# A change to a kernel

A Trainium2 kernel in raw Bass. Each change is traced through the code before it is run; then its result is given, and at the end why.

## The inputs

The reference program's inputs, by name, type and shape:

~~~text
x: float32 [2, 1024, 256]
ctx_1024: float32 [2, 154, 256]
mask_SxS_bc0: bool [1024, 1024]
L0_xattn_Wq: float32 [256, 256]
L0_xattn_Wk: float32 [256, 256]
L0_xattn_Wv: float32 [256, 256]
L0_xattn_hist_W: float32 [256, 512]
L0_xattn_hist_b: float32 [512]
L0_xattn_hist_ln_g: float32 [512]
L0_xattn_hist_ln_b: float32 [512]
L0_xattn_ctx_W1: float32 [512, 128]
L0_xattn_ctx_b1: float32 [128]
L0_xattn_ctx_W2: float32 [128, 1]
L0_xattn_ctx_b2: float32 [1]
L0_xattn_kg_W1: float32 [512, 256]
L0_xattn_kg_b1: float32 [256]
L0_xattn_kg_ln_g: float32 [256]
L0_xattn_kg_ln_b: float32 [256]
L0_xattn_kg_W2: float32 [256, 144]
L0_xattn_kg_b2: float32 [144]
L0_xattn_proj_W: float32 [256, 256]
L0_xattn_proj_b: float32 [256]
L0_ffn_norm_w: float32 [256]
L0_ffn_w_macro: float32 [4, 256]
L0_ffn_w_micro: float32 [4, 2, 256]
L0_ffn_w1: float32 [8, 512, 256]
L0_ffn_w2: float32 [8, 256, 512]
~~~

## The kernel

This version passes the check below. Parts that the changes do not touch are left out, as marked.

~~~python
from contextlib import ExitStack
import concourse.bass as bass
from concourse import mybir
ALU = mybir.AluOpType
ACT = mybir.ActivationFunctionType
F32 = mybir.dt.float32
F32R = mybir.dt.float32r
BF16 = mybir.dt.bfloat16
X = mybir.AxisListType.X
P = 128
B, T, D = 2, 1024, 256
H, HD = 16, 16
# ... lines 13 to 15 left out
LPAD, RPAD = 3, 1
W = LPAD + T + RPAD
TAPS = 9
# ... lines 19 to 21 left out
NU = 2 * B
GH = 4
NG = NU * UH // GH
QB = 512
# ... lines 26 to 59 left out
HALF_SLOTS = 5
# ... lines 61 to 70 left out
def build(nc, x, ctxT, hist_W, ctx_W1, kg_W1, kg_W2, Wq, Wk, Wv, proj_W, vecs, wrT, w1T, w2T, mask, out,
          debug=None):
    kern_d = nc.dram_tensor("kern_scratch", (B, H * TAPS), F32, kind="Internal").ap()
    qs_d = nc.dram_tensor("q_parts_scratch", (2, NU, P, 3, T), F32, kind="Internal").ap()
    ks_d = nc.dram_tensor("k_parts_scratch", (2, NU, P, W), F32, kind="Internal").ap()
    ao_d = nc.dram_tensor("attn_scratch", (B * T, D), F32, kind="Internal").ap()
    qk_d = nc.dram_tensor("general_qk_scratch", (2, NU * P, W), F32, kind="Internal").ap()
    v_d = nc.dram_tensor("general_v_scratch", (B * H, P, TB, HD), F32, kind="Internal").ap()
    oh_d = nc.dram_tensor("general_out_scratch", (B * H, P, TB, HD), F32, kind="Internal").ap()
    x1_d = nc.dram_tensor("residual_scratch", (B * T, D), F32, kind="Internal").ap()
    xdisp_d, ydisp_d = ([nc.dram_tensor(f"{n}_sorted{b}", (NTILE * P, D), F32, kind="Internal").ap() for b in range(B)]
                        for n in ("x", "y"))
    with ExitStack() as whole:
# ... lines 84 to 92 left out
        with ExitStack() as two:
# ... lines 94 to 116 left out
            with nc.Else():
                block2(nc, sem, ident, qT, kT, vaug, vaug_t, kerP, consts, khi, klo, K, qs_d, ks_d, ao_d)
        if debug and debug("b2", locals()):
            return
        block3(nc, sem, ident, vkeep, x, ao_d, x1_d, xdisp_d, ydisp_d, proj_W, wrT, w1T, w2T, out)
def block1(nc, sem, ident, ones, vkeep, const_ready, vkeep_in, qT, kT, vaug, vaug_t, kerP,
           consts, khi, klo, K, xdisp_d, ks_d, kern_d, x, ctxT, hist_W, ctx_W1, kg_W1, kg_W2, Wq, Wk, Wv, vecs, mask, mask_flag):
    identb, mask_q, mask_k, first_neg, sumsel = consts
    with ExitStack() as ctx:
# ... lines 126 to 160 left out
        banks = [ctx.enter_context(nc.psum_tensor(f"work{i}", [P, 512], F32)) for i in range(4)]
# ... lines 162 to 178 left out
        before = [0, 12, 16, 20, 24, 28, 32, 36]
# ... lines 180 to 184 left out
        def _(sp):
# ... lines 186 to 201 left out
            for part, t in enumerate((khi, klo)):
# ... lines 203 to 209 left out
            for u in range(NU):
                b, half = divmod(u, 2)
                row = kern_d[b:b + 1, half * UH * TAPS:(half + 1) * UH * TAPS]
# ... lines 213 to 218 left out
        def _(pool):
# ... lines 220 to 256 left out
            nc.gpsimd.tensor_tensor(klo[:], kT[:, 0, :], khi[:].bitcast(F32), ALU.subtract).then_inc(khilo_ready, 1)
        @block.tensor
        def _(pe):
            pe.wait_ge(const_ready, 2)
            done = [0]
            def take():
                i = done[0]
                done[0] += 1
                bank = banks[i % 4]
# ... lines 266 to 268 left out
                if item[0] == "xT":
                    _, c, n = item
                    pe.wait_ge(xn_ready, 4 * n + 4)
                    for k in range(4):
                        last = nc.tensor.transpose(bank[:, k * P:(k + 1) * P],
                                                   x_sb[:, 4 * n + k, c * P:(c + 1) * P], ident[:])
                elif item[0] == "qk":
                    _, which, u, blk = item
                    b, half = divmod(u, 2)
# ... lines 278 to 280 left out
                    t0 = b * T + blk * QB
                    for c in range(DC):
                        last = nc.tensor.matmul(bank[:], (wq, wk)[which][:, c, half * P:(half + 1) * P],
                                                xnT[:, c, t0:t0 + QB], start=(c == 0), stop=(c == DC - 1))
                else:
                    t = item[1]
                    for c in range(DC):
                        last = nc.tensor.matmul(bank[:, 0:D], xnT[:, c, t * P:(t + 1) * P], wv[:, c, :],
# ... lines 289 to 325 left out
            for t in range(NCT):
                b, part = divmod(t, 2)
# ... lines 328 to 331 left out
            for c in range(CW // P):
                for t in range(NCT):
                    b, part = divmod(t, 2)
# ... lines 335 to 357 left out
        def _(act):
            done = [0]
            def take():
                i = done[0]
                done[0] += 1
                bank, item = banks[i % 4], ring[i]
                act.wait_ge(work_full, i + 1)
                if item[0] == "xT":
                    _, c, n = item
                    ins = nc.scalar.copy(xnT[:, c, n * 512:(n + 1) * 512], bank[:])
                elif item[0] == "qk":
# ... lines 369 to 371 left out
                    dst = (qT, kT)[which][:, u, LPAD + blk * QB:LPAD + (blk + 1) * QB]
                    ins = nc.scalar.mul(dst, bank[:], HD ** -0.5 if which == 0 else 1.0)
                else:
                    t = item[1]
                    ins = nc.scalar.copy(vaug_t[:, t, :, 0:HD], bank[:, 0:D].rearrange("p (h d) -> p h d", d=HD))
# ... lines 377 to 395 left out
            nc.scalar.copy(ccT[:], cbank[3][:, 0:CW // P * B].rearrange("p (c b) -> p c b", b=B)).then_inc(ctx_act, 1)
# ... lines 397 to 403 left out
            nc.scalar.copy(kgT[:], cbank[1][:, 0:DC * B].rearrange("p (c b) -> p c b", b=B)).then_inc(ctx_act, 1)
# ... lines 405 to 408 left out
        def _(dve):
            s = Steps(dve, dve_steps)
            def compare_mask(a, b_):
                for t in range(a, b_):
# ... lines 413 to 427 left out
            for t in range(NT):
                nc.vector.tensor_scalar(x_sb[:, t, :], x_sb[:, t, :], mv[:, t, 0:1], rstd[:, t:t + 1],
                                        ALU.subtract, ALU.mult).then_inc(xn_ready, 1)
# ... lines 431 to 443 left out
            for t in range(NCT):
                s.mark(nc.vector.tensor_scalar(eh[:, t, :], eh[:, t, :], emv[:, t, 0:1], erstd[:, t:t + 1],
                                               ALU.subtract, ALU.mult))
# ... lines 447 to 472 left out
            nc.vector.tensor_tensor(awr[:], scores, aws[:, 0:B].unsqueeze(2).to_broadcast([1, B, 2 * S2]),
                                    ALU.subtract).then_inc(ctx_dve, 1)
# ... lines 475 to 492 left out
            s.link(nc.vector.tensor_scalar(kg[:], kg[:], ks[:, 0:1], kstats[:, 7:8], ALU.subtract, ALU.mult))
# ... lines 494 to 499 left out
            nc.vector.tensor_tensor(kp[:], kp[:], ks[:, 0:H].unsqueeze(2).to_broadcast([B, H, TAPS]),
                                    ALU.subtract).then_inc(ctx_dve, 1)
            dve.wait_ge(ctx_act, 9)
            s.link(nc.vector.tensor_reduce(ks[:, 0:H], kp[:], X, ALU.add))
            s.link(nc.vector.reciprocal(ks[:, H:2 * H], ks[:, 0:H]))
            nc.vector.tensor_tensor(kp[:], kp[:], ks[:, H:2 * H].unsqueeze(2).to_broadcast([B, H, TAPS]),
                                    ALU.mult).then_inc(ctx_dve, 1)
            dve.wait_ge(vrow_in, 16)
            nc.vector.tensor_copy(vkeep[:], vrow[:, 0:NKEEP]).then_inc(vkeep_in, 1)
def newton(nc, s, r, v):
    with ExitStack() as c:
        t = c.enter_context(nc.sbuf_tensor(f"newton{s.n}", [r.shape[0], r.shape[1]], F32))
        s.link(nc.vector.tensor_tensor(t[:], r, r, ALU.mult))
        s.link(nc.vector.tensor_tensor(t[:], t[:], v, ALU.mult))
        s.link(nc.vector.tensor_scalar(t[:], t[:], -0.5, 1.5, ALU.mult, ALU.add))
        s.link(nc.vector.tensor_tensor(r, r, t[:], ALU.mult))
def block2(nc, sem, ident, qT, kT, vaug, vaug_t, kerP, consts, khi, klo, K, qs_d, ks_d, ao_d):
    identb, mask_q, mask_k, first_neg, sumsel = consts
    with ExitStack() as ctx:
        def sb(name, shape, dt=F32):
            return ctx.enter_context(nc.sbuf_tensor(name, shape, dt))
        Q1 = sb("Q1", [MROW + 1, 2 * GH, T], F32R)
        Q2 = sb("Q2", [MROW, 2, GH, QB], F32R)
        qf = sb("qf", [P, 3, QB])
        q1a, q2a, q2b = (sb(n, [P, QB]) for n in ("q1a", "q2a", "q2b"))
        qhi, qlo = (sb(n, [P, 3, QB], F32R) for n in ("qhi", "qlo"))
        pa = sb("pa", [P, QB])
        dprod = sb("dprod", [P, 2, T])
        d01 = sb("d01", [P, 2, TB, UH])
        mx = sb("mx", [P, GH, TB + (T - QB) // P])
        nm = sb("nm", [P, GH, TB])
        mrow = sb("mrow", [GH * TB, P])
        e01 = sb("e01", [P, 2, 2, TB, GH])
        esum = sb("esum", [P, 2, TB, GH])
        vprev = sb("vprev", [P, TB, GH, HD])
        own = sb("own", [P, 2, TB, GH, HD])
        Pt = sb("Pt", [P, 2, GH, QB])
        oT = sb("oT", [P, 2, QB])
# ... lines 538 to 543 stand in the diff
        dve_steps, pool_steps = sem("dve_steps2"), sem("pool_steps2")
        taps_done = sem("taps_done")
        qhi_ready, qlo_ready = sem("qhi_ready"), sem("qlo_ready")
        khilo_ready = sem("khilo_ready")
        dprod_ready = sem("dprod_ready")
        qhi_out, qlo_out, k_out = sem("qhi_out"), sem("qlo_out"), sem("k_out")
        kq1_in = [sem(f"kq1_in{i}") for i in range(2 * GH)]
        q2_in = [sem(f"q2_in{i}") for i in range(2)]
        ring_full, ring_free = sem("ring_full"), sem("ring_free")
        nm_ready, mrow_in = sem("nm_ready"), sem("mrow_in")
        dless_ready, e01_ready = sem("dless_ready"), sem("e01_ready")
        vprev_in, own_ready = sem("vprev_in"), sem("own_ready")
        s_full, p_ready, pv_done = sem("s_full"), sem("p_ready"), sem("pv_done")
        o_ready = sem("o_ready")
        ao_ready, ao_out = sem("ao_ready"), [sem(f"ao_out{i}") for i in range(2)]
        def ucol(t, u, t0, shift):
            return t[:, u, LPAD + t0 + shift:LPAD + t0 + shift + QB]
        def stage_ring(g):
            out = []
            nxt = g + 1
            if nxt < NG:
                if nxt % 2 == 0 and g >= 0:
                    out.append((0, ("diag", nxt // 2)))
                first = FIRST_MAX if g >= 0 else 0
                per = -(-len(CHUNKS) // (LAST_MAX + 1 - FIRST_MAX)) if g >= 0 else len(CHUNKS)
                for n, c in enumerate(CHUNKS):
                    out.append((first + n // per, ("max", nxt, c)))
                if g < 0:
                    out.append((0, ("diag", nxt // 2)))
                out.append((NI if g < 0 else LAST_MAX + 1, ("turn_m", nxt)))
            if g >= 0:
                out.append((7, ("out", g, 0)))
            if g >= 1:
                out.append((3, ("out", g - 1, 1)))
            return sorted(out, key=lambda a: a[0])
        rings = {g: stage_ring(g) for g in range(-1, NG + 1)}
        rings[NG] = [(0, ("out", NG - 1, 1))]
        def stage_items(g, slot):
# ... lines 582 to 597 stand in the diff
                    sp.dma_start(ks_d[1, u], klo[:].bitcast(F32)).then_inc(k_out, 16)
            def load_kq1(g):
                u, h0 = g // 2, GH * (g % 2)
                if g >= 2:
                    sp.wait_ge(pv_done, NI * (g - 1))
                    sp.wait_ge(s_full, 2 * NI * (g - 1))
                if u:
                    sp.wait_ge(k_out, 32 * u)
                sp.wait_ge(qhi_out, 32 * (u + 1))
                for h in range(GH):
                    slot, r = GH * (g % 2) + h, HD * (h0 + h)
                    if u:
                        load_keys(sp, K, ks_d, u, h0 + h, slot, kq1_in[slot])
                    for part in range(2):
                        sp.dma_start(Q1[part * KROWS:(part + 1) * KROWS, slot, :].bitcast(F32),
                                     qs_d[0, u, r:r + HD]).then_inc(kq1_in[slot], 16)
            def load_q2(g, qb):
                u, h0 = g // 2, GH * (g % 2)
                if g >= 1:
                    sp.wait_ge(s_full, 2 * (NI * (g - 1) + (QB // P if qb == 0 else NI)))
                sp.wait_ge(qlo_out, 32 * (u + 1))
                for h in range(GH):
                    r = HD * (h0 + h)
                    for part in range(2):
                        sp.dma_start(Q2[part * KROWS:(part + 1) * KROWS, qb, h, :].bitcast(F32),
                                     qs_d[1, u, r:r + HD, :, qb * QB:(qb + 1) * QB]).then_inc(q2_in[qb], 16)
            def load_vprev(g):
                b, h0 = g // 4, GH * (g % 4)
                if g >= 1:
                    sp.wait_ge(own_ready, 3 * g)
                for k in range(TB):
                    sp.dma_start(vprev[1:P, k, :, :],
                                 vaug_t[0:P - 1, b * TB + k, h0:h0 + GH, 0:HD]).then_inc(vprev_in, 16)
                    sp.dma_start(vprev[0:1, k, :, :],
                                 vaug_t[P - 1:P, b * TB + max(k - 1, 0), h0:h0 + GH, 0:HD]).then_inc(vprev_in, 16)
            def place_max(g):
                sp.wait_ge(ring_free, ring_index[("turn_m", g)] + 1)
                s0 = GH * (g % 2)
                sp.dma_start(Q1[MROW:MROW + 1, s0:s0 + GH, :].bitcast(F32), mrow[:]).then_inc(mrow_in, 16)
            def write_ao(g, qb):
                n = 2 * g + qb
                sp.wait_ge(ao_ready, n + 1)
                b, h0 = g // 4, GH * (g % 4)
# ... lines 641 to 649 stand in the diff
            load_vprev(0)
            place_max(0)
            for g in range(NG):
                if g + 1 < NG and g >= 1:
                    load_kq1(g + 1)
                if g >= 1:
                    write_ao(g - 1, 1)
                if g + 1 < NG:
# ... lines 658 to 671 stand in the diff
            for done in ao_out:
                sp.wait_ge(done, 16 * NG)
        @block.gpsimd
        def _(pool):
            s = Steps(pool, pool_steps)
            def prepare(u):
                if u:
                    if u > 1:
                        pool.wait_ge(k_out, 32 * (u - 1))
                    nc.gpsimd.tensor_copy(khi[:], kT[:, u, :]).then_inc(khilo_ready, 1)
                    pool.wait_ge(khilo_ready, 2 * u - 1)
                    nc.gpsimd.tensor_tensor(klo[:], kT[:, u, :], khi[:].bitcast(F32),
                                            ALU.subtract).then_inc(khilo_ready, 1)
                if u:
                    pool.wait_ge(ring_full, ring_index[("diag", u - 1)] + 1)
# ... lines 687 to 694 stand in the diff
                        s.link(nc.gpsimd.tensor_tensor(dp, dp, pa[:], ALU.add))
                        s.link(nc.gpsimd.tensor_tensor(pa[:], terms[2][0], ucol(kT, u, t0, terms[2][1]), ALU.mult))
                        nc.gpsimd.tensor_tensor(dp, dp, pa[:], ALU.add).then_inc(dprod_ready, 1)
                        pool.wait_ge(dprod_ready, 2 * (2 * u + half) + kind + 1)
            def own_terms(g):
                b, h0, w = g // 4, GH * (g % 4), g % 2
                pool.wait_ge(e01_ready, g + 1)
                if g >= 2:
                    pool.wait_ge(ao_ready, 2 * (g - 1))
                e = [e01[:, w, k, :, :].unsqueeze(3).to_broadcast([P, TB, GH, HD]) for k in range(2)]
                nc.gpsimd.tensor_tensor(esum[:, w], e01[:, w, 0], e01[:, w, 1], ALU.add).then_inc(own_ready, 1)
                s.mark(nc.gpsimd.tensor_tensor(own[:, w], vaug_t[:, b * TB:(b + 1) * TB, h0:h0 + GH, 0:HD], e[0],
                                               ALU.mult))
                pool.wait_ge(vprev_in, 16 * 2 * TB * (g + 1))
                nc.gpsimd.tensor_tensor(vprev[:], vprev[:], e[1], ALU.mult).then_inc(own_ready, 1)
                pool.wait_ge(own_ready, 3 * g + 2)
                pool.wait_ge(pool_steps, s.n)
                nc.gpsimd.tensor_tensor(own[:, w], own[:, w], vprev[:], ALU.add).then_inc(own_ready, 1)
            prepare(0)
            own_terms(0)
            for g in range(NG):
                if g % 2 == 0 and g // 2 + 1 < NU:
                    prepare(g // 2 + 1)
                if g + 1 < NG:
                    own_terms(g + 1)
        @block.scalar
        def _(act):
# ... lines 722 to 729 stand in the diff
                off = max(0, kt * P - qb * QB)
                act.wait_ge(s_full, 2 * n + pair + 1)
                if n >= 2:
                    act.wait_ge(pv_done, n - 1)
                nc.scalar.activation(Pt[:, n % 2, 2 * pair:2 * pair + 2, off:QB], spair[pair][:, :, off:QB],
                                     ACT.Exp).then_inc(p_ready, 1)
            def turn_out(g, qb):
                act.wait_ge(pv_done, g * NI + (QB // P if qb == 0 else NI))
                if g >= 1:
                    act.wait_ge(ring_full, ring_index[("out", g - 1, qb)] + 1)
                nc.scalar.copy(oT[:, qb, :], pv[qb][:]).then_inc(o_ready, 1)
            def own_exps(g):
                act.wait_ge(dless_ready, g + 1)
                nc.scalar.activation(e01[:, g % 2], e01[:, g % 2], ACT.Exp).then_inc(e01_ready, 1)
            round_q(0)
            round_q(1)
            own_exps(0)
            for g in range(NG):
                for i in range(NI):
                    for pair in range(2):
                        exps(g, i, pair)
                    if i == 1 and g >= 1:
                        turn_out(g - 1, 1)
                    if i == 5:
                        turn_out(g, 0)
                    if g % 2 == 0 and g // 2 + 1 < NU and i in (HALF_SLOTS - 2, 2 * HALF_SLOTS - 2):
                        round_q(2 * (g // 2 + 1) + i // HALF_SLOTS)
                if g + 1 < NG:
                    own_exps(g + 1)
            turn_out(NG - 1, 1)
        @block.tensor
# ... lines 761 to 769 stand in the diff
                    for kind in range(2):
                        for k in range(TB):
                            col = (kind * TB + k) * UH
                            last = nc.tensor.matmul(bank[:, col:col + UH], dprod[:, kind, k * P:(k + 1) * P],
                                                    sumsel[:], start=True, stop=True)
                elif it[0] == "max":
                    _, g, (h, qt, c) = it
                    slot = GH * (g % 2) + h
                    if (qt, c) == (0, 0):
                        pe.wait_ge(kq1_in[slot], 64 * (g // 2) + 32)
                    lo, hi = c * QB, min((c + 1) * QB, (qt + 1) * P)
                    ma, mb = max(qt * P - 2, lo), hi
                    masked = mb > ma
                    last = nc.tensor.matmul(bank[:, 0:hi - lo], Q1[0:MROW, slot, qt * P:(qt + 1) * P],
                                            K[0:MROW, slot, lo:hi], start=True, stop=not masked)
                    if masked:
                        o = ma - (qt * P - 2)
                        last = nc.tensor.matmul(bank[:, ma - lo:mb - lo], identb[:], mask_q[:, o:o + mb - ma],
                                                start=False, stop=True)
                elif it[0] == "turn_m":
                    g = it[1]
                    pe.wait_ge(nm_ready, g + 1)
                    last = nc.tensor.transpose(bank[0:GH * TB, 0:P], nm[:].rearrange("p h t -> p (h t)"), ident[:])
                else:
                    _, g, qb = it
                    pe.wait_ge(o_ready, 2 * g + qb + 1)
                    for k in range(4):
                        last = nc.tensor.transpose(bank[:, k * P:(k + 1) * P], oT[:, qb, k * P:(k + 1) * P], ident[:])
                last.then_inc(ring_full, 1)
            def scores(g, i, pair, ring_between):
                n = g * NI + i
                qb, kt = ITEMS[i]
                q0, q1 = max(kt * P, qb * QB), (qb + 1) * QB
                if n >= 1:
                    pe.wait_ge(p_ready, 2 * (n - 1) + pair + 1)
                if i == 0:
                    pe.wait_ge(mrow_in, 16 * (g + 1))
                if kt == 0:
                    pe.wait_ge(q2_in[qb], 128 * (g + 1))
                ma, mb = max(kt * P, q0), min(kt * P + P + 2, q1)
                masked = mb > ma
                for j in range(2):
# ... lines 812 to 815 left out
                    bank = spair[pair][:, j, :]
                    o = q0 - qb * QB
                    keys = slice(kt * P, (kt + 1) * P)
                    nc.tensor.matmul(bank[:, o:QB], K[:, slot, keys], Q1[:, slot, q0:q1], start=True, stop=False)
                    last = nc.tensor.matmul(bank[:, o:QB], K[0:MROW, slot, keys], Q2[:, qb, h, o:QB],
                                            start=False, stop=not masked)
                    if masked:
                        a, b_ = ma - qb * QB, mb - qb * QB
                        last = nc.tensor.matmul(bank[:, a:b_], identb[:], mask_k[:, ma - kt * P:mb - kt * P],
                                                start=False, stop=True)
                last.then_inc(s_full, 1)
            def weigh(g, i):
                n = g * NI + i
                qb, kt = ITEMS[i]
                off = max(0, kt * P - qb * QB)
                pe.wait_ge(p_ready, 2 * (n + 1))
                if kt == 0 and g >= 1:
                    pe.wait_ge(o_ready, 2 * (g - 1) + qb + 1)
                t = (g // 4) * TB + kt
                for h in range(GH):
                    c0 = (t * H + GH * (g % 4) + h) * VW
                    last = nc.tensor.matmul(pv[qb][32 * h:32 * h + 32, off:QB], vaug[:, c0:c0 + 32],
                                            Pt[:, n % 2, h, off:QB], start=(kt == 0),
                                            stop=(kt == (qb + 1) * QB // P - 1))
                last.then_inc(pv_done, 1)
            for s_ in range(NI + 1):
                for it in stage_items(-1, s_):
                    ring_take(it)
            for g in range(NG):
                for i in range(NI):
                    items = [it for it in stage_items(g, i) if it[0] != "turn_m"]
                    late = stage_items(g, i)[len(items):]
                    def ring_between(m):
                        for it in items[m:m + 1]:
                            ring_take(it)
                    for pair in range(2):
                        scores(g, i, pair, ring_between)
                        ring_between(2 * pair + 1)
                    if i:
                        weigh(g, i - 1)
                    for it in items[4:] + late:
                        ring_take(it)
                weigh(g, NI - 1)
            for it in stage_items(NG, 0):
                ring_take(it)
        @block.vector
        def _(dve):
            s = Steps(dve, dve_steps)
# ... lines 864 to 883 stand in the diff
                        if (i, j) == (0, 2):
                            ins.then_inc(taps_done, 1)
                        else:
                            s.mark(ins)
            def low_parts(n):
# ... lines 889 to 898 stand in the diff
                    ins.then_inc(ring_free, 1)
                    dve.wait_ge(ring_free, n + 1)
                    s.mark(nc.vector.tensor_scalar(d01[:, 1, 0, :], d01[:, 1, 0, :], first_neg[:, 0:1], None, ALU.add))
                elif it[0] == "max":
                    _, g, (h, qt, c) = it
                    width = min((c + 1) * QB, (qt + 1) * P) - c * QB
                    col = chunk_column(qt, c)
                    nc.vector.tensor_reduce(mx[:, h, col:col + 1], bank[:, 0:width], X, ALU.max).then_inc(ring_free, 1)
                elif it[0] == "turn_m":
                    g = it[1]
                    if g:
                        dve.wait_ge(mrow_in, 16 * g)
                    nc.vector.tensor_copy(mrow[:], bank[0:GH * TB, 0:P]).then_inc(ring_free, 1)
                else:
                    _, g, qb = it
                    w, rows = g % 2, slice(4 * qb, 4 * qb + 4)
                    o = bank[:].rearrange("p (k h e) -> p k h e", k=4, h=GH)
                    m = 2 * g + qb
                    dve.wait_ge(own_ready, 3 * (g + 1))
                    if m:
                        dve.wait_ge(ao_ready, m)
                    if m >= 2:
                        dve.wait_ge(ao_out[m % 2], 16 * (m // 2))
                    s.mark(nc.vector.tensor_tensor(rl[:], o[:, :, :, HD], esum[:, w, rows, :], ALU.add))
                    ins = nc.vector.tensor_tensor(num[:], o[:, :, :, 0:HD], own[:, w, rows, :, :], ALU.add)
                    ins.then_inc(ring_free, 1)
                    dve.wait_ge(ring_free, n + 1)
                    s.link(nc.vector.reciprocal(rl[:], rl[:]))
                    nc.vector.tensor_tensor(ao[:, m % 2], num[:], rl[:].unsqueeze(3).to_broadcast([P, 4, GH, HD]),
                                            ALU.mult).then_inc(ao_ready, 1)
            def finish_max(g):
                hh = GH * (g % 2)
                dv = [d01[:, k, :, hh:hh + GH] for k in range(2)]
                last = max(ring_index[("max", g, CHUNKS[-1])], ring_index[("diag", g // 2)])
                dve.wait_ge(ring_free, last + 1)
                dve.wait_ge(dve_steps, s.n)
                hi = (T - QB) // P
                s.link(nc.vector.tensor_tensor(mx[:, :, TB - hi:TB], mx[:, :, TB - hi:TB], mx[:, :, TB:TB + hi], ALU.max))
                for k in range(2):
                    s.link(nc.vector.tensor_tensor(mx[:, :, 0:TB], mx[:, :, 0:TB],
                                                   dv[k].rearrange("p t h -> p h t"), ALU.max))
                if g:
                    dve.wait_ge(ring_full, ring_index[("turn_m", g - 1)] + 1)
                nc.vector.tensor_scalar(nm[:].bitcast(F32R), mx[:, :, 0:TB], -1.0, None, ALU.mult).then_inc(nm_ready, 1)
                dve.wait_ge(nm_ready, g + 1)
                if g >= 2:
                    dve.wait_ge(own_ready, 3 * (g - 1))
# ... lines 946 to 954 stand in the diff
            for it in stage_items(-1, NI):
                ring_give(it)
            for g in range(NG):
                more = g % 2 == 0 and g // 2 + 1 < NU
                n0 = 2 * (g // 2 + 1)
                for i in range(NI):
                    items = stage_items(g, i)
                    half, third = divmod(i, HALF_SLOTS)
                    if i == LAST_MAX + 1 and g + 1 < NG:
                        finish_max(g + 1)
                    for m in range(max(len(items), 3)):
                        for it in items[m:m + 1]:
                            ring_give(it)
                        if more and half < 2 and third < 3 and m < 3:
                            taps(n0 + half, [3 * third + m])
                    if more and half < 2 and third == HALF_SLOTS - 1:
                        low_parts(n0 + half)
            for it in stage_items(NG, 0):
                ring_give(it)
def general_attention(nc, sem, ident, qT, kT, vaug_t, mask, kern_d, qk_d, v_d, oh_d, ao_d):
    HEADS = B * H
    NP2 = NQB * TB
    with ExitStack() as ctx:
        def sb(name, shape, dt=F32):
            return ctx.enter_context(nc.sbuf_tensor(name, shape, dt))
        mask_words = sb("g_mask", [P, TB, T // 4], mybir.dt.int32)
        keep = sb("g_keep", [P, TB, T], BF16)
        drop = sb("g_drop", [P, TB, T], BF16)
        shift = sb("g_shift", [P, 3, P])
        corner = sb("g_corner", [P, 2, P])
        qh, kh = sb("g_q", [HD, T]), sb("g_k", [HD, T])
        vh = sb("g_v", [P, TB, HD])
        taps = sb("g_taps", [P, TAPS])
        band = sb("g_band", [P, 3, P])
        part = sb("g_part", [P, 3, P])
        edge = sb("g_edge", [P, 2, 3, P])
        s0 = sb("g_s0", [P, TB, T + 2])
        sc = sb("g_sc", [P, T])
# ... lines 993 to 996 left out
        spare = sb("g_spare", [P, 1])
        sbank, cbank, tbank = ([ctx.enter_context(nc.psum_tensor(f"g_{n}bank{i}", [P, QB], F32)) for i in range(2)]
# ... lines 999 to 1001 left out
        masks_ready, shifts_ready, steps, psteps = (sem(n) for n in ("g_masks", "g_shifts", "g_steps", "g_psteps"))
# ... lines 1003 to 1009 left out
        def _(sp):
            sp.dma_start(mask_words[:], mask.rearrange("(t p) k -> p t k", p=P)).then_inc(mask_in, 16)
            for n, t in enumerate((qT, kT)):
# ... lines 1013 to 1019 left out
            with sp.Fori(0, HEADS) as i:
                row0 = sp.snap(i * HD)
                sp.wait_ge(o_free, i * TB + 1)
                for n, t in enumerate((qh, kh)):
# ... lines 1024 to 1026 left out
                sp.dma_start(taps[:], row.partition_broadcast(P).rearrange("p o t -> p (o t)")).then_inc(head_in, 16)
# ... lines 1028 to 1030 left out
            for b in range(B):
                for h in range(H):
                    dst = ao_d[b * T:(b + 1) * T, h * HD:(h + 1) * HD].rearrange("(t p) d -> p t d", p=P)
                    sp.dma_start(dst, oh_d[b * H + h]).then_inc(written, 16)
            sp.wait_ge(written, 16 * HEADS)
        @block.gpsimd
        def _(pool):
# ... lines 1038 to 1043 left out
            for n, base in enumerate((1 - P, P - 1)):
                s.link(nc.gpsimd.affine_select(out=corner[:, n, :], in_=corner[:, n, :], compare_op=ALU.not_equal,
                                               fill=1.0, base=base, pattern=[[-1, P]], channel_multiplier=1))
            nc.gpsimd.memset(spare[:], 0.0).then_inc(shifts_ready, 1)
        @block.tensor
        def _(pe):
            with pe.Fori(0, HEADS) as i:
                pe.wait_ge(head_in, i * 64 + 64)
                for n in range(NP2):
                    qt, c = divmod(n, NQB)
# ... lines 1054 to 1058 left out
                for qt in range(TB):
                    for c in range(NQB):
# ... lines 1061 to 1064 left out
                        for m, (w, t, j) in enumerate(taken):
# ... lines 1066 to 1081 left out
        def _(act):
            act.sem_inc(t_free, 2)
            with act.Fori(0, HEADS) as i:
                for qt in range(TB):
                    act.wait_ge(max_ready, i * TB + qt + 1)
                    nc.scalar.activation(pr[:], sc[:], ACT.Exp, bias=nmax[:, 0:1], accum_out=total[:]).then_inc(p_ready, 1)
                    for c in range(NQB):
                        act.wait_ge(t_full, i * NP2 + NQB * qt + c + 1)
                        nc.scalar.copy(prT[:, 4 * c:4 * c + 4, :].rearrange("p k q -> p (k q)"), tbank[c][:]).then_inc(t_free, 1)
        @block.vector
        def _(dve):
# ... lines 1093 to 1102 left out
            with dve.Fori(0, HEADS) as i:
                dve.wait_ge(head_in, i * 64 + 64)
                tap = [taps[:, 3 * r:3 * r + 3].unsqueeze(2).to_broadcast([P, 3, P]) for r in range(3)]
                wide = lambda a: a.unsqueeze(1).to_broadcast([P, 3, P])
                nc.vector.tensor_tensor(band[:], wide(shift[:, 0, :]), tap[0], ALU.mult).then_inc(steps, 1)
                nc.vector.tensor_tensor(part[:], wide(shift[:, 1, :]), tap[1], ALU.mult).then_inc(steps, 1)
                dve.wait_ge(steps, i * NS + 2)
                nc.vector.tensor_tensor(band[:], band[:], part[:], ALU.add).then_inc(steps, 1)
                dve.wait_ge(steps, i * NS + 3)
                nc.vector.tensor_tensor(part[:], wide(shift[:, 2, :]), tap[2], ALU.mult).then_inc(steps, 1)
                dve.wait_ge(steps, i * NS + 4)
                nc.vector.tensor_tensor(band[:], band[:], part[:], ALU.add).then_inc(steps, 1)
                nc.vector.tensor_tensor(edge[:, 0], wide(corner[:, 0, :]), tap[0], ALU.mult).then_inc(steps, 1)
                nc.vector.tensor_tensor(edge[:, 1], wide(corner[:, 1, :]), tap[2], ALU.mult).then_inc(bands_ready, 1)
                for n in range(NP2):
                    qt, c = divmod(n, NQB)
# ... lines 1119 to 1121 left out
                for qt in range(TB):
# ... lines 1123 to 1134 left out
                    nc.vector.reciprocal(spare[:], total[:]).then_inc(spare_ready, 1)
                    dve.wait_ge(spare_ready, i * TB + qt + 1)
                    nc.vector.tensor_scalar(oh[:, qt, :], obank[:, 0:HD], spare[:, 0:1], None, ALU.mult).then_inc(o_free, 1)
def block3(nc, sem, ident, vkeep, x, ao_d, x1_d, xdisp_d, ydisp_d, proj_W, wrT, w1T, w2T, out):
# ... lines 1139 to 1147 left out
    with ExitStack() as ctx:
# ... lines 1149 to 1192 left out
        misc = [ctx.enter_context(nc.psum_tensor(f"misc{i}", [P, 512], F32)) for i in range(2)]
# ... lines 1194 to 1223 left out
        index = {it: n for n, it in enumerate(order)}
# ... lines 1225 to 1227 left out
        def low_part(eng, i):
            w, _, c, j = pieces[i]
            hi, lo = (t[:, c, j * WC:(j + 1) * WC] for t in w)
            return eng.tensor_tensor(lo, lo.bitcast(F32), hi.bitcast(F32), ALU.subtract)
# ... lines 1232 to 1242 left out
        def _(sp):
# ... lines 1244 to 1247 left out
            for i, (w, dram, c, j) in enumerate(pieces):
# ... lines 1249 to 1251 left out
            for n in range(ALL):
                ph, i = divmod(n, NTILE)
# ... lines 1254 to 1269 left out
        def _(pool):
# ... lines 1271 to 1285 left out
            def gather(ph):
# ... lines 1287 to 1289 left out
                for m in range(2 * HT):
# ... lines 1291 to 1293 left out
                    t, w = divmod(m, 2)
# ... lines 1295 to 1321 left out
        def _(pe):
            def take(it):
                i = index[it]
                bank = misc[i % 2]
                if i >= 2:
                    pe.wait_ge(misc_free[i % 2], i // 2)
                kind, n = it[0:2]
                if kind in ("aoT", "x"):
                    _, _, c, q = it
                    if kind == "aoT":
# ... lines 1332 to 1334 left out
                    for j in range(4):
                        last = nc.tensor.transpose(bank[:, j * P:(j + 1) * P], xn[:, 4 * q + j, c * P:(c + 1) * P], ident[:])
                elif kind == "proj":
# ... lines 1338 to 1341 left out
                    for j in range(2):
                        t = 2 * it[2] + j
                        for c in range(DC):
                            last = nc.tensor.matmul(bank[:, j * D:(j + 1) * D], xnT[:, c, t * P:(t + 1) * P],
                                                    proj_w[:, c, :], start=(c == 0), stop=(c == DC - 1))
                elif kind == "logits":
# ... lines 1348 to 1350 left out
                    for t in range(HT):
                        for c in range(DC):
                            last = nc.tensor.matmul(bank[:, t * NE12:(t + 1) * NE12], xnT[:, c, t * P:(t + 1) * P],
                                                    wr[:, c, :], start=(c == 0), stop=(c == DC - 1))
                else:
                    pe.wait_ge(chosen_ready, n + 1)
                    flags = chosen_b[:].rearrange("p t e -> p (t e)")
                    for j, m in enumerate((tri, onesb)):
                        last = nc.tensor.matmul(bank[:, j * HT * E:(j + 1) * HT * E], m[:], flags, start=True, stop=True)
# ... lines 1360 to 1367 left out
            def hidden(n, e):
# ... lines 1369 to 1376 left out
                for a, b_ in ((0, 0), (1, 0), (0, 1)):
                    for c in range(DC):
                        last = nc.tensor.matmul(hb[n % 2][:], xT[a][:, n % 2, c * P:(c + 1) * P],
                                                w1[b_][:, c, bass.ds(at, F)], start=(m == 0), stop=(m == 3 * DC - 1))
# ... lines 1381 to 1389 left out
            def outward(n, e):
# ... lines 1391 to 1395 left out
                for a, b_ in ((0, 0), (1, 0), (0, 1)):
                    for f in range(FC):
                        last = nc.tensor.matmul(yb[:], hT[a][:, n % 2, f * P:(f + 1) * P],
                                                w2[b_][:, f, bass.ds(at, D)], start=(m == 0), stop=(m == 3 * FC - 1))
                        m += 1
                last.then_inc(y_full, 1)
            def expert_of(n):
                ph, i = divmod(n, NTILE)
# ... lines 1404 to 1411 left out
            for n in range(ALL + 2):
# ... lines 1413 to 1418 left out
                if n < ALL:
                    for it in items_at(*divmod(n, NTILE)):
# ... lines 1421 to 1424 left out
        def _(act):
            def weight_hi(i):
# ... lines 1427 to 1429 left out
                nc.scalar.copy(hi, lo.bitcast(F32)).then_inc(whi_done, 1)
            def side(ph, i):
                n = ph + 1
                for it in items_at(ph, i):
                    if it[0] in ("aoT", "x"):
# ... lines 1435 to 1443 left out
                        drained(nc.scalar.copy(xnT[:, c, q * 512:(q + 1) * 512], misc[k % 2][:]), it)
# ... lines 1445 to 1458 left out
            def high_h(n):
# ... lines 1460 to 1462 left out
                nc.scalar.copy(hT[0][:, n % 2, :], tb[n % 2][:]).then_inc(hhi_done, 1)
            def high_x(n):
# ... lines 1465 to 1467 left out
                nc.scalar.copy(xT[0][:, n % 2, :], xb[:]).then_inc(xhi_done, 1)
            def write_y(n):
                ph, i = divmod(n, NTILE)
# ... lines 1471 to 1477 left out
            for n in range(ALL + 4):
# ... lines 1479 to 1484 left out
                if n < ALL:
                    side(*divmod(n, NTILE))
# ... lines 1487 to 1489 left out
        def _(dve):
# ... lines 1491 to 1538 left out
            def less_maximum(n):
# ... lines 1540 to 1548 left out
                s.link(eng.tensor_tensor(lg[:, :, 0:G], lg[:, :, 0:G], wide(mm[:, :, 0], G), ALU.subtract))
                eng.tensor_tensor(pairs, pairs, mm[:, :, 1:1 + G].unsqueeze(3).to_broadcast([P, HT, G, 2]),
                                  ALU.subtract).then_inc(logits_less, 1)
            def choose_groups(n):
# ... lines 1553 to 1562 left out
                for d in range(1, G):
                    s.link(eng.tensor_tensor(ge[:, :, 0:G - d], p[:, :, 0:G - d], p[:, :, d:G], ALU.is_ge))
                    s.link(eng.tensor_tensor(rk[:, :, d:G], rk[:, :, d:G], ge[:, :, 0:G - d], ALU.add))
                    s.link(eng.tensor_tensor(rk[:, :, 0:G - d], rk[:, :, 0:G - d], ge[:, :, 0:G - d], ALU.subtract))
            def choose_experts(n):
# ... lines 1568 to 1572 left out
                s.link(eng.tensor_tensor(flags[:, :, :, 1], sel[:], flags[:, :, :, 0], ALU.subtract))
# ... lines 1574 to 1585 left out
                s.link(eng.tensor_tensor(c4[:, :, :, 1], wg[:], c4[:, :, :, 0], ALU.subtract))
            def count(n):
# ... lines 1588 to 1603 left out
                s.link(eng.tensor_tensor(base[:], ends[:], tiles_e[:], ALU.subtract))
                s.link(eng.tensor_scalar(base[:], base[:], float(P), 1.0, ALU.mult, ALU.add))
            def sort(n):
                b = n % B
                s.mark(eng.tensor_tensor(place[:], cum[:, 0], cum[:, 1], ALU.add))
                s.link(eng.tensor_tensor(tot[:], base[:].unsqueeze(1).to_broadcast([P, HT, E]), tot[:], ALU.subtract))
# ... lines 1610 to 1613 left out
                s.link(eng.tensor_tensor(chosen[:], chosen[:], last_one[:], ALU.subtract))
# ... lines 1615 to 1626 left out
            def side(ph, i):
# ... lines 1628 to 1639 left out
                if n < B and i == LN_AT + 1:
                    root_end(0, ln_std, n + 1)
                    for t in range(HT):
                        zt = z[:, b * HT + t, :]
                        s.mark(eng.tensor_scalar(zt, xn[:, t, :], mv[:, t, 0:1], sd[:, 0, t:t + 1], ALU.subtract, ALU.mult))
# ... lines 1645 to 1686 left out
            def low_h(n):
                dve.wait_ge(hhi_done, n + 1)
                eng.tensor_tensor(hT[1][:, n % 2, :], tb[n % 2][:], hT[0][:, n % 2, :].bitcast(F32),
                                  ALU.subtract).then_inc(hlo_done, 1)
            def low_x(n):
                dve.wait_ge(xhi_done, n + 1)
                eng.tensor_tensor(xT[1][:, n % 2, :], xb[:], xT[0][:, n % 2, :].bitcast(F32),
                                  ALU.subtract).then_inc(xlo_done, 1)
# ... lines 1695 to 1706 left out
            for n in range(ALL + 2):
# ... lines 1708 to 1713 left out
                if n < ALL:
                    side(*divmod(n, NTILE))
            for i in range(NTILE):
                side(PH, i)
def kernel(**inputs):
# ... lines 1719 to 1724 left out
    args = {name: nc.dram_tensor(f"in_{name}", a.shape, _mybir.dt.from_np(a.dtype), kind="ExternalInput").ap()
            for name, a in arrays.items()}
    out = nc.dram_tensor("out_x", (B * T, D), F32, kind="ExternalOutput").ap()
# ... lines 1728 to 1751 left out
~~~

## The check

Each version is built for the chip and then run in the instruction-level simulator with its race detector on. The run must end, and the outputs must be finite and agree with the reference within bounds. A version can fail by a data race, a semaphore race, a deadlock, NaN or inf, wrong values, a read of memory that it has not written, or a refusal by the build. The simulator fills memory that was never written with NaN and refuses most reads of bytes that still belong to an earlier tile.

## Change 1, to the kernel above

~~~diff
--- before.py
+++ after.py
@@ -538,6 +538,11 @@
         rl = sb("rl", [P, 4, GH])
         num = sb("num", [P, 4, GH, HD])
         ao = sb("ao", [P, 2, 4, GH, HD])
+        def tap_buffers(n):
+            if n != 1:
+                return qf[:], q1a[:], q2a[:], q2b[:]
+            spare = Pt[:].rearrange("p a h q -> p (a h) q")
+            return spare[:, 0:3, :], spare[:, 3, :], spare[:, 4, :], spare[:, 5, :]
         spair = [ctx.enter_context(nc.psum_tensor(f"spair{i}", [P, 2, QB], F32)) for i in range(2)]
         ringb = [ctx.enter_context(nc.psum_tensor(f"ring{i}", [P, QB], F32)) for i in range(2)]
         pv = [ctx.enter_context(nc.psum_tensor(f"pv{i}", [P, QB], F32)) for i in range(NQB)]
@@ -582,16 +587,21 @@
             return [it for s_, it in rings[g] if s_ == slot]
         flat = [it for g in range(-1, NG + 1) for s_ in range(NI + 1) for it in stage_items(g, s_)]
         ring_index = {it: n for n, it in enumerate(flat)}
+        first_banks = ringb + [spair[a][:, b_, :] for a in range(2) for b_ in range(2)]
+        PRO = len(stage_items(-1, 0))
+        def ring_bank(n):
+            return first_banks[n % 6] if n < PRO else ringb[n % 2]
         block = ctx.enter_context(nc.Block())
         @block.sync
         def _(sp):
-            def write_parts(n):
+            def write_high(n):
                 u, half = divmod(n, 2)
-                t0 = half * QB
                 sp.wait_ge(qhi_ready, n + 1)
-                sp.dma_start(qs_d[0, u, :, :, t0:t0 + QB], qhi[:].bitcast(F32)).then_inc(qhi_out, 16)
+                sp.dma_start(qs_d[0, u, :, :, half * QB:(half + 1) * QB], qhi[:].bitcast(F32)).then_inc(qhi_out, 16)
+            def write_low(n):
+                u, half = divmod(n, 2)
                 sp.wait_ge(qlo_ready, n + 1)
-                sp.dma_start(qs_d[1, u, :, :, t0:t0 + QB], qlo[:].bitcast(F32)).then_inc(qlo_out, 16)
+                sp.dma_start(qs_d[1, u, :, :, half * QB:(half + 1) * QB], qlo[:].bitcast(F32)).then_inc(qlo_out, 16)
                 if half == 0 and u:
                     sp.wait_ge(khilo_ready, 2 * u)
                     sp.dma_start(ks_d[0, u], khi[:].bitcast(F32)).then_inc(k_out, 16)
@@ -641,9 +651,11 @@
                 r0 = b * T + qb * QB
                 dst = ao_d[r0:r0 + QB, h0 * HD:(h0 + GH) * HD].rearrange("(k p) d -> p k d", p=P)
                 sp.dma_start(dst, ao[:, n % 2, :, :, :].rearrange("p k h d -> p k (h d)")).then_inc(ao_out[n % 2], 16)
-            write_parts(0)
-            write_parts(1)
+            write_high(0)
+            write_high(1)
             load_kq1(0)
+            write_low(0)
+            write_low(1)
             load_kq1(1)
             load_q2(0, 0)
             load_q2(0, 1)
@@ -658,14 +670,16 @@
                     load_vprev(g + 1)
                 more = g % 2 == 0 and g // 2 + 1 < NU
                 if more:
-                    write_parts(g + 2)
+                    write_high(g + 2)
+                    write_low(g + 2)
                 if g + 1 < NG:
                     load_q2(g + 1, 0)
                 write_ao(g, 0)
                 if g + 1 < NG:
                     place_max(g + 1)
                 if more:
-                    write_parts(g + 3)
+                    write_high(g + 3)
+                    write_low(g + 3)
                 if g + 1 < NG:
                     load_q2(g + 1, 1)
             write_ao(NG - 1, 1)
@@ -687,8 +701,9 @@
                 for half in range(2):
                     t0 = half * QB
                     pool.wait_ge(taps_done, 2 * u + half + 1)
-                    for kind, terms in enumerate((((qf[:, 0, :], -1), (q1a[:], 0), (q2a[:], 1)),
-                                                  ((qf[:, 0, :], -2), (qf[:, 1, :], -1), (q2b[:], 0)))):
+                    q_, a1, a2, b2 = tap_buffers(2 * u + half)
+                    for kind, terms in enumerate((((q_[:, 0, :], -1), (a1, 0), (a2, 1)),
+                                                  ((q_[:, 0, :], -2), (q_[:, 1, :], -1), (b2, 0)))):
                         dp = dprod[:, kind, t0:t0 + QB]
                         s.mark(nc.gpsimd.tensor_tensor(dp, terms[0][0], ucol(kT, u, t0, terms[0][1]), ALU.mult))
                         s.link(nc.gpsimd.tensor_tensor(pa[:], terms[1][0], ucol(kT, u, t0, terms[1][1]), ALU.mult))
@@ -722,8 +737,9 @@
             def round_q(n):
                 act.wait_ge(taps_done, n + 1)
                 if n:
+                    act.wait_ge(qlo_ready, n)
                     act.wait_ge(qhi_out, 16 * n)
-                nc.scalar.copy(qhi[:], qf[:]).then_inc(qhi_ready, 1)
+                nc.scalar.copy(qhi[:], tap_buffers(n)[0]).then_inc(qhi_ready, 1)
             def exps(g, i, pair):
                 n = g * NI + i
                 qb, kt = ITEMS[i]
@@ -761,9 +777,11 @@
         def _(pe):
             def ring_take(it):
                 n = ring_index[it]
-                bank = ringb[n % 2]
-                if n >= 2:
-                    pe.wait_ge(ring_free, n - 1)
+                bank = ring_bank(n)
+                if 6 <= n < PRO:
+                    pe.wait_ge(ring_free, n - 5)
+                elif n >= PRO:
+                    pe.wait_ge(ring_free, n if n == PRO else n - 1)
                 if it[0] == "diag":
                     u = it[1]
                     pe.wait_ge(dprod_ready, 4 * (u + 1))
@@ -864,20 +882,21 @@
             def taps(n, steps):
                 u, half = divmod(n, 2)
                 t0 = half * QB
-                if n and 0 in steps:
+                if n > 1 and 0 in steps:
                     dve.wait_ge(qhi_ready, n)
                     dve.wait_ge(dprod_ready, 2 * n)
                     dve.wait_ge(qlo_ready, n)
                 q = [ucol(qT, u, t0, i - 1) for i in range(3)]
                 k = [[kerP[:, u, 3 * i + j:3 * i + j + 1] for j in range(3)] for i in range(3)]
-                mid = {0: (qf[:, 0, :], qf[:, 0, :]), 1: (q1a[:], q1a[:]), 2: (q2a[:], q2b[:])}
+                q_, a1, a2, b2 = tap_buffers(n)
+                mid = {0: (q_[:, 0, :], q_[:, 0, :]), 1: (a1, a1), 2: (a2, b2)}
                 for step in steps:
                     i, j = 2 - step // 3, step % 3
                     if i == 2:
                         s.mark(nc.vector.tensor_scalar(mid[j][0], q[2], k[2][j], None, ALU.mult))
                     else:
                         src = mid[j][0] if i == 1 else mid[j][1]
-                        dst = mid[j][1] if i == 1 else qf[:, j, :]
+                        dst = mid[j][1] if i == 1 else q_[:, j, :]
                         if j == 0:
                             dve.wait_ge(dve_steps, s.n)
                         ins = nc.vector.scalar_tensor_tensor(dst, q[i], k[i][j], src, ALU.mult, ALU.add)
@@ -889,10 +908,10 @@
                 dve.wait_ge(qhi_ready, n + 1)
                 if n:
                     dve.wait_ge(qlo_out, 16 * n)
-                nc.vector.tensor_tensor(qlo[:], qf[:], qhi[:].bitcast(F32), ALU.subtract).then_inc(qlo_ready, 1)
+                nc.vector.tensor_tensor(qlo[:], tap_buffers(n)[0], qhi[:].bitcast(F32), ALU.subtract).then_inc(qlo_ready, 1)
             def ring_give(it):
                 n = ring_index[it]
-                bank = ringb[n % 2]
+                bank = ring_bank(n)
                 dve.wait_ge(ring_full, n + 1)
                 if it[0] == "diag":
                     ins = nc.vector.tensor_copy(d01[:].rearrange("p c t h -> p (c t h)"), bank[:, 0:2 * TB * UH])
@@ -946,9 +965,11 @@
                 for k in range(2):
                     ins = nc.vector.tensor_tensor(e01[:, g % 2, k], dv[k], nm[:].rearrange("p h t -> p t h"), ALU.add)
                     s.mark(ins) if k == 0 else ins.then_inc(dless_ready, 1)
-            for half in range(2):
-                taps(half, range(9))
-                low_parts(half)
+            taps(0, range(9))
+            taps(1, range(3))
+            low_parts(0)
+            taps(1, range(3, 9))
+            low_parts(1)
             for it in stage_items(-1, 0):
                 ring_give(it)
             finish_max(0)
~~~

### Trace

Step 1. Hunks in order.
- `tap_buffers(n)`: n=1 gets a view of `Pt`, as slots 0..5 of [P,8,QB]; all other n keep `qf, q1a, q2a, q2b`.
- `first_banks`, `PRO`, `ring_bank`: the prologue ring rotates over two `ringb` banks plus four `spair` banks.
- `write_parts` is split into `write_high` (`qhi_ready`, `qhi_out`) and `write_low` (`qlo_ready`, `qlo_out`, `k_out`).
- The SP prologue issues both highs, then `load_kq1(0)`, then both lows. The SP main loop calls high and low back to back.
- Pool `prepare` and `round_q` read through `tap_buffers`. `round_q` gains `act.wait_ge(qlo_ready, n)`.
- `ring_take` has new waits on `ring_free`. `ring_give` takes its bank from `ring_bank`.
- `taps` guards its waits with `n > 1`. `low_parts` reads `tap_buffers(n)[0]`. The DVE prologue is interleaved.

Step 2. Names and views. `Pt` is [P,2,4,QB], F32, and "p a h q -> p (a h) q" merges adjacent axes into 8 slots. `spare[:, 0:3, :]` has `qf`'s shape, and slots 3, 4, 5 have the shape of `q1a`, `q2a`, `q2b`. `Pt` is allocated above the def. `ringb` is a list, so the sum with the spair APs is a list. Slicing such an AP again is what `scores` already does with `bank[:, o:QB]`. No SBUF or PSUM is added.

Step 3. Does each tap land where its reader looks? For n=1, steps 0..2 (i=2) write slot 0, slot 3 and slot 4. Steps 3..5 (i=1) read those and write slot 0, slot 3 and slot 5 (`mid[2][1]`). Steps 6..8 write slots 0, 1, 2 from slots 0, 3, 5. Pool then reads slots 0, 3, 4 and slots 0, 1, 5, matching qf0, q1a, q2a and qf0, qf1, q2b. Every slot is written before its read. The split after `range(3)` is safe because step 3 has j=0 and executes `dve.wait_ge(dve_steps, s.n)`. `low_parts(0)` increments only `qlo_ready`, so `s.n` is not disturbed.

Step 4. Can `taps(1)` run with no waits? It writes only `Pt`, which nothing else in block2 has touched by then. For n=2, `qf` was last read for n=0. The waits are `qhi_ready` 2, `dprod_ready` 4 and `qlo_ready` 2, past every reader of n=0 and n=1. For n=3 they are 3, 6, 3, covering n=2 in the same buffers. The guard removes only waits with no shared buffer behind them.

Step 5. `round_q(1)` overwrites `qhi`, which `low_parts(0)` reads. Previously `taps(1)` waited on `qlo_ready` 1. Now `act.wait_ge(qlo_ready, n)` with n=1 does so directly. The DMA reader is covered by `qhi_out` 16. The new wait closes the question.

Step 6. Does the first exp overwrite slots still being read? `exps(0,0,0)` writes `Pt[:,0,0:2]`, slots 0 and 1, after `s_full` 1. The readers of n=1 are ACT itself earlier in its queue, DVE `low_parts(1)`, and Pool half 1. `scores(0,0,0)` waits on `mrow_in` 16. That DMA follows `place_max(0)`'s wait on `ring_free` for turn_m, which DVE gives after `low_parts(1)`; `low_parts(1)`'s completion is also carried by `qlo_ready` 2 into SP's `write_low(1)`, which precedes `place_max(0)`. For Pool, the PE diag item waits on `dprod_ready` 4, reached only by the last add of half 1, kind 1. That add is preceded by linked steps and by the wait on the previous `dprod_ready`. PE issues its scores after that wait. Slots 4 and 5 are first written by item n=1, later still. Ordered on every path.

Step 7. Ring counts. `rings[-1]` places every max chunk and one diag at slot 0 and turn_m at NI. `CHUNKS` is left out; with N chunks, PRO = N+1 and turn_m has index PRO. Items 0..5 take six distinct banks without a wait. Item 6 reuses bank 0 and waits on `ring_free` 1, so item 0 is freed. Item 20 waits on 15, so item 14 is freed. Item PRO-1 waits on PRO-6, its own predecessor PRO-7 freed. At n=PRO the wait is PRO: every prologue item is freed. At PRO+1 the wait is again PRO, covering whichever prologue item last held that bank. At PRO+2 it is PRO+1, freeing turn_m. Each `ring_give` branch increments `ring_free` once, and DVE takes items in the same order. No bank is reused early, whatever N is.

Step 8. Do `scores` collide with DVE reads of spair? PE itself waited on `ring_free` PRO for turn_m before the first scores, so every reduce from those banks had finished. While the prologue runs, PE writes and DVE reads different 2 KiB banks. The accumulation bits are also safe: the Trainium skill's PSUM page says `first_mm` clears the bits over the whole bank, and each max item opens with `start=True`; so does the first matmul of `scores` in each bank. The masked follow-up lands on columns just written. Diag groups do not accumulate.

Step 9. Deadlock search in the prologue. DVE: taps(0), three steps of taps(1), then `qhi_ready` 1. ACT gives that after `taps_done` 1. `low_parts(0)` gives `qlo_ready` 1; the rest of taps(1) gives `taps_done` 2. `round_q(1)` needs `taps_done` 2, `qlo_ready` 1 and `qhi_out` 16, the last from `write_high(0)`. SP `write_high(1)` then proceeds, and `load_kq1(0)` waits on `qhi_out` 32 only, since u=0 and g=0. `write_low(0)` gives `qlo_out` 16, which `low_parts(1)` needs; `write_low(1)` follows on `qlo_ready` 2. Nothing in `load_kq1(0)` depends on the lows. No cycle.

Step 10. Can two DMAs in flight fill one semaphore? The skill's DMA page warns of that. `write_high(1)` needs `qhi_ready` 2, whose producer already waited for `qhi_out` 16. `write_low(1)` needs `qlo_ready` 2, whose producer waited for `qlo_out` 16. The increments stay serial, so 32 means both landed.

Step 11. Later rounds. `round_q(3)` waits on `qlo_ready` 3, but `taps_done` 4 already implies it, as taps(3) waits on `qlo_ready` 3 first. SP keeps high-then-low order, and the khi/klo writes stay under `half == 0 and u`. Nothing new blocks.

Step 12. Weighing: no fault found. The riskiest new access is `exps(0,0,·)` writing `Pt` over the n=1 taps. It is closed by `pe.wait_ge(dprod_ready, 4 * (u + 1))` for Pool and `pe.wait_ge(mrow_in, 16 * (g + 1))` for DVE. The `qhi` overwrite is closed by the added `qlo_ready` wait. The forecast is a pass, the remaining doubt lying in lines left out.

Verdict before the run: it passes the check (chance of passing: 91 in 100).

### Result

The version passed the check.

## Why change 1 passed

A near version failed with a data race:

~~~text
RaceCondition: Single-core race (core 0)
WRITE(qhi) without proper synchronization with prior op READ(qhi) which is DVE instruction #156, but this WRITE is only synchronized with DVE instructions through #155.
Prior Instruction I-6187 : DVE TensorTensor wait:S[qhi_ready]>=1 out=[dt.float32r@qlo_set:[[1536, 128], [1, 1536]]] in=[dt.float32@qf_set:[[1536, 128], [1, 1536]], dt.float32@qhi_set:[[1536, 128], [1, 1536]]] op=AluOpType.subtract  update:S[qlo_ready]++1
Current Instruction I-2445 : ACT TensorCopy wait:S[qhi_out]>=16 out=[dt.float32r@qhi_set:[[1536, 128], [1, 1536]]] in=[dt.float32@Pt_set:[[4096, 128], [1, 1536]]]  update:S[qhi_ready]++1
~~~

From that version to this one:

~~~diff
--- before.py
+++ after.py
@@ -738,4 +738,5 @@
                 act.wait_ge(taps_done, n + 1)
                 if n:
+                    act.wait_ge(qlo_ready, n)
                     act.wait_ge(qhi_out, 16 * n)
                 nc.scalar.copy(qhi[:], tap_buffers(n)[0]).then_inc(qhi_ready, 1)
@@ -965,8 +966,9 @@
                     ins = nc.vector.tensor_tensor(e01[:, g % 2, k], dv[k], nm[:].rearrange("p h t -> p t h"), ALU.add)
                     s.mark(ins) if k == 0 else ins.then_inc(dless_ready, 1)
-            for half in range(2):
-                taps(half, range(9))
-            for half in range(2):
-                low_parts(half)
+            taps(0, range(9))
+            taps(1, range(3))
+            low_parts(0)
+            taps(1, range(3, 9))
+            low_parts(1)
             for it in stage_items(-1, 0):
                 ring_give(it)
~~~

The riskiest place is `round_q(1)`, which overwrites `qhi`, read by `low_parts(0)` as `qhi[:].bitcast(F32)`. Before the change, `taps(1)` itself waited `dve.wait_ge(qlo_ready, n)` with n = 1, so `taps_done` 2 could not arrive until that subtraction was done. Moving the n = 1 taps into `Pt` changes the guard to `if n > 1 and 0 in steps`, and that wait goes; in this version `low_parts(0)` still stands on DVE ahead of the last tap of n = 1, so `taps_done` 2 still cannot arrive until that subtraction is done. The added `act.wait_ge(qlo_ready, n)` orders the pair directly too, since `low_parts(0)` ends in `.then_inc(qlo_ready, 1)`.

The near version lacks that line and issues both taps before either `low_parts`. Its message names the pair. The reader I-6187 waits `qhi_ready>=1` and reads `qf_set` and `qhi_set`, so it is `low_parts(0)`, DVE #156. The writer I-2445 copies `Pt_set` into `qhi` after `qhi_out>=16`, so it is `round_q(1)`, ordered with DVE only through #155. The `qhi_out` wait covers the DMA that reads `qhi`, not DVE.

The rule comes from the message: a write on one engine must be synchronized with the prior read on another engine. The two differing hunks were run together. The wait orders the pair by itself; the new order of taps without the added wait is not run.

On a chip. No chip run of this version is shown, and a pass in the simulator leaves that open.

The trace in hindsight. The forecast was right. Step 5 decided it: it found the `qlo_ready` wait that the new guard removes and the one added on ACT, for the same pair the near version's message names. Step 4 passes over `qhi` where it says the guard "removes only waits with no shared buffer behind them": the `qlo_ready` wait at n = 1 also ordered the overwrite of `qhi` after `low_parts(0)`, though the place of `low_parts(0)` ahead of the last tap of n = 1 on DVE does so too. Step 5 takes up `qhi`. Step 6's ordering of the first exps after the n = 1 readers of `Pt` agrees with the pass on its schedule.

To carry over. When a buffer is moved to drop a wait, list every buffer that wait protected, also through later engines that follow its semaphore chain, and check that each reader, DVE as well as DMA, is still waited on before the overwrite.
